# A change to a kernel

A Trainium2 kernel in raw Bass. Each change is traced through the code before it is run; then its result is given, and at the end why.

## The inputs

From the reference program:

~~~python
kernel_name = 'mk_macaron_d1_jaxref_r8_652b7c'
~~~

The reference program's inputs, by name, type and shape:

~~~text
L0_attn_x: float32 [2, 512, 512]
L0_attn_Wq: float32 [4096, 512]
L0_attn_Wk: float32 [1024, 512]
L0_attn_Wv: float32 [1024, 512]
L0_attn_Wo: float32 [512, 4096]
L0_attn_q_norm_w: float32 [128]
L0_attn_k_norm_w: float32 [128]
L0_ffn_gate_w: float32 [1792, 512]
L0_ffn_gate_su: float32 [1792, 4]
L0_ffn_gate_sv: float32 [4, 512]
L0_ffn_up_w: float32 [1792, 512]
L0_ffn_up_su: float32 [1792, 4]
L0_ffn_up_sv: float32 [4, 512]
L0_ffn_down_w: float32 [512, 1792]
L0_ffn_down_su: float32 [512, 4]
L0_ffn_down_sv: float32 [4, 1792]
~~~

## The kernel

This version passes the check below. Parts that the changes do not touch are left out, as marked.

~~~python
import itertools
from collections import namedtuple
from contextlib import ExitStack
import numpy as np
import concourse.bass as bass
from concourse import mybir
F32, F32R, I32 = mybir.dt.float32, mybir.dt.float32r, mybir.dt.int32
ALU = mybir.AluOpType
ACT = mybir.ActivationFunctionType
AX = mybir.AxisListType
P = 128
BANKS = 8
B, S, DM = 2, 512, 512
KC = DM // P
TB = S // P
H, HKV, HD = 32, 8, 128
G = H // HKV
QKVW = (G + 2) * HD
HALF = QKVW // 2
FI = 1792
R = 4
CH = 2
STACK = 2 * 4 * R
# ... lines 24 to 36 left out
assert FFN_W == KC * QKVW == 8 * HALF and G * DM <= FFN_W
SEVEN = {1: ("a11", "b11", "y"), 2: ("a12", "b21", "x"), 6: ("s2", "t2", "y"), 5: ("s1", "t1", "z"),
         7: ("s3", "t3", "y"), 4: ("a22", "t4", "y"), 3: ("s4", "b22", "z")}
Y_BANKS, Z_BANKS = range(0, 2), range(2, 4)
PLAIN = (0, STEPS - 1), (0,)
A = ("a11", "a12", "a21", "a22")
MIXES = ("t1", "t2", "t3", "t4")
GATED = ((0, 0), (1, 1), (1, 0), (0, 1))
# ... lines 45 to 50 stand in the diff
FIRST_PAIRED = SEVEN_FROM * B * TB
SEVEN_QKV = {1: ("a11", "b11"), 2: ("a12", "b21"), 6: ("s2", "t2"), 5: ("s1", "t1"), 7: ("s3", "t3"), 4: ("a22", "t4"),
             3: ("s4", "b22")}
QKV_ROOMS = 7
# ... lines 55 to 61 stand in the diff
    with ExitStack() as ctx:
        def sb(name, shape, dt=F32, stack=ctx):
            return stack.enter_context(nc.sbuf_tensor(name, [P, *shape], dt))
        def semaphore(name):
            return ctx.enter_context(nc.semaphore(name))
        full = [semaphore(f"full{i}") for i in range(BANKS)]
        evac = [semaphore(f"evac{i}") for i in range(BANKS)]
        banks = [ctx.enter_context(nc.psum_tensor(f"bank{i}", [P, 512], F32)) for i in range(BANKS)]
        x_in = [semaphore(f"x_in{t}") for t in range(B * TB)]
        fix_in, norm_in, x_out = semaphore("fix_in"), semaphore("norm_in"), semaphore("x_out")
        w_in = {k: semaphore(f"w_in_{k}") for k in (*KINDS, "qkv", "o")}
        x_kept = semaphore("x_kept")
        ring_in, ring_out = ([semaphore(f"ring_{n}{i}") for i in range(2)] for n in ("in", "out"))
        w_out = {k: semaphore(f"w_out_{k}") for k in KINDS}
        fac_in = {k: semaphore(f"fac_in_{k}") for k in KINDS}
        fix_hi, fac_hi, ffn_hi, qkv_hi, o_hi = (semaphore(f"{n}_hi") for n in ("fix", "fac", "ffn", "qkv", "o"))
        xn_hi, d_hi_done, kT_hi_done, qT_hi_done, probT_hi_done, oT_hi_done = (
            semaphore(f"{n}_hi_done") for n in ("xn", "d", "kT", "qT", "probT", "oT"))
        token_sums_hi = semaphore("token_sums_hi")
        rows_copied, v_hi_done, exp_done, prob_done = (semaphore(n) for n in ("rows_copied", "v_hi_done", "exp_done", "prob_done"))
        prob_shared = semaphore("prob_shared")
        fix_lo, fac_lo, ffn_lo, qkv_lo, o_lo = (semaphore(f"{n}_lo") for n in ("fix", "fac", "ffn", "qkv", "o"))
        xn_pool_done = semaphore("xn_pool_done")
        whole_pair_done, token_sums_done, token_sums_lo, qkv_mixed, v_lo_done = (
            semaphore(n) for n in ("whole_pair_done", "token_sums_done", "token_sums_lo", "qkv_mixed", "v_lo_done"))
# ... lines 87 to 92 stand in the diff
            semaphore(n) for n in ("xn_done", "d_done", "sums_done", "root_done", "ln_root_done", "inverse_done", "own"))
        xr, token_sums = [], []
        for u in range(PAIRS):
            with ExitStack() as before:
                xr += [sb(f"x_rows{2 * u + n}", [DM], F32, before) for n in range(2)]
                if u == 0:
                    fix_all = sb("fix", [2 * DM], F32R, before)
                elif u == 1:
                    fac_raw = {k: sb(f"fac_raw_{k}", [2 * P], F32, before)[0:STACK, :] for k in KINDS}
                elif u == 2:
                    fac_all = {k: sb(f"fac_{k}", [2 * P], F32R, before) for k in KINDS}
            sum_h = sb(f"sum_h{u}", [4, 2 * P], F32R)
# ... lines 105 to 110 stand in the diff
        norm_ws, w_product, q_scale = sb("norm_ws", [2]), sb("w_product", [1]), sb("q_scale", [HKV])
        stats, mv = sb("stats", [B * TB, 6]), sb("mv", [B * TB, 2])
# ... lines 113 to 116 left out
        bias = sb("bias", [G, S])
# ... lines 118 to 154 left out
        v_h, v_l = sb("v_h", [B, TB, HD], F32R), sb("v_l", [B, TB, HD], F32R)
# ... lines 156 to 158 left out
        prob = sb("prob", [G, S])
        probT_h, probT_l = sb("probT_h", [TB, G, P], F32R), sb("probT_l", [TB, G, P], F32R)
        oT_h, oT_l = sb("oT_h", [G, P], F32R), sb("oT_l", [G, P], F32R)
# ... lines 162 to 171 left out
        qkv_raw.update(t1=xn_flat[:, 0:2 * HALF], t2=xn_flat[:, 2 * HALF:4 * HALF], t3=qkv_raw["b12"], t4=xn_flat[:, 2 * HALF:4 * HALF])
        pair_whole = [xn_flat[:, n * KC * 2 * P:(n + 1) * KC * 2 * P].rearrange("p (k c) -> p k c", k=KC) for n in range(2)]
        def unit(n):
            g, bi = divmod(n, B * TB)
            return g, *divmod(bi, TB)
# ... lines 177 to 212 left out
        def sevens(p, s):
            return sum(seven(*at) for at in itertools.product(range(2), range(STEPS)) if at <= (p, s))
        def xn_nth(L, b, t):
            return (L * B + b) * TB + t
# ... lines 217 to 219 left out
        MIX_ORDER = (0, 2, 1, 3)
        def mixed_tokens(p, at):
            return mixes[p][2][:, at, :, :]
        QKV_SPLITS = [(g, block) for g in range(HKV) for block in QKV_BLOCKS[g]]
        QKV_WHEN = ({2: ("b11", "b21"), 3: ("b12", "b22")},
                    {2: ("b11", "b21"), 3: ("t2", "t1"), 4: ("t3", "t4", "b22")})
        QKV_MIX_WHEN = {3: ("t1", "t2", "t3"), 4: ("t4",)}
        QKV_MIXES = [(g, block) for g in range(SEVEN_FROM, HKV) for block in ("t1", "t2", "t3", "t4")]
        def qkv_nth(g, block):
            return QKV_SPLITS.index((g, block))
        def qkv_place(g, block):
            at = QKV_BLOCKS[g][block]
            return qkv_h[at], qkv_l[at]
        def in_halves(n):
            return unit(n)[2] == 0 and 0 < n < UNITS - LEAD
        def paired(n):
            return FIRST_PAIRED <= n < UNITS
        def last_with(g, block):
            last = (g + 1) * B * TB - 1
            if g < SEVEN_FROM:
                return results["left" if block in ("b11", "b21") else "right", last]
# ... lines 241 to 250 stand in the diff
            return G // 2 if n in SHARED else G
        results = {}
        def tensor_program():
# ... lines 254 to 268 left out
            def scale_weights(s, kind):
                pe.wait_ge(fac_lo, SCALES.index((s, kind)) + 1)
# ... lines 271 to 283 left out
            def turn_normed(L, b, blocks=range(TB)):
                for t in blocks:
                    if (L, b, t) in XN_POOL:
                        pe.wait_ge(xn_pool_done, XN_POOL.index((L, b, t)) + 1)
                    else:
                        pe.wait_ge(xn_done, XN_DVE.index((L, b, t)) + 1)
# ... lines 290 to 293 left out
            def gate_up(p, s, c, b, halves=(0, 1)):
                _, w_h, w_l = room[p]
                pe.wait_ge(ffn_lo, split_nth(p, s, A[2 * c + 1]) + 1)
                turned = results["xn", 2 * p, b, TB - 1]
# ... lines 298 to 307 left out
            def first_gate_up(p):
                _, w_h, w_l = room[p]
                two = [result("gate_up", p, 0, 0, 0, half) for half in range(2)]
# ... lines 311 to 319 left out
                for part, (w_part, t_part) in enumerate(((w_h, xnT_lo), (w_l, xnT_hi))):
                    if part == 0:
                        turned = results["xn", 2 * p, 0, TB - 1]
# ... lines 323 to 458 left out
            def project(n, part):
                g, b, t = unit(n)
                if g == 0:
                    turned = results["xn", 1, b, t]
# ... lines 463 to 537 left out
            def turn_probabilities(n):
                for j in range(unit(n)[2] + 1):
                    r, bank = result("turn_prob", n, j)
                    for h in range(G):
                        if j == 0 and h < own_heads(n):
                            pe.wait_ge(prob_done, sum(own_heads(u) for u in range(n)) + h + 1)
                        elif j == 0:
                            pe.wait_ge(prob_shared, sum(G - own_heads(u) for u in range(n)) + h - own_heads(n) + 1)
                        last = pe.transpose(bank[:, h * P:(h + 1) * P], prob[:, h, j * P:(j + 1) * P], ident[:, :])
                    last.then_inc(full[r.bank], 1)
            def weigh_values(n):
                _, b, i = unit(n)
                if paired(n):
                    pe.wait_ge(v_lo_done, n - FIRST_PAIRED + 1)
                else:
# ... lines 553 to 567 stand in the diff
                weighed = results["values", n]
                pe.wait_ge(evac[weighed.bank], weighed.nth)
                r, bank = result("out", n)
                for h in range(G):
                    if n % (B * TB) == 0:
                        pe.wait_ge(o_lo, g * G + h + 1)
                    last = matmul3(bank[:, :], (oT_h[:, h, :], oT_l[:, h, :]), (o_h[:, h, :], o_l[:, h, :]), h == 0, h == G - 1)
                last.then_inc(full[r.bank], 1)
            def slot(n):
                ahead = n + LEAD
                first, second = paired(ahead) and n % 2 == 0, paired(ahead) and n % 2 == 1
                if ahead == FIRST_PAIRED:
                    rotation[0] = range(1, BANKS)
                scores(n)
                if ahead >= UNITS:
                    if ahead > UNITS:
                        project_out(n - 2)
                    if n + 1 < UNITS:
                        turn_rows(n + 1)
# ... lines 587 to 594 stand in the diff
                elif second:
                    product_qkv(ahead - 1, 5)
                    product_qkv(ahead - 1, 7)
                elif ahead < UNITS:
                    project(ahead, "left")
# ... lines 600 to 613 stand in the diff
            pe.wait_ge(ident_done, 2)
            turn_normed(0, 0)
# ... lines 616 to 636 left out
        def scalar_program():
            def load_first():
                act.dma_start(lo_rows, factor_lo).then_inc(fix_in, 16)
                act.dma_start(fac_raw["gu0"], ffn_fac[0, 0]).then_inc(fac_in["gu0"], 16)
# ... lines 641 to 671 left out
            def turn_normed(L, b, blocks=range(TB)):
                for t in blocks:
# ... lines 674 to 676 left out
                    turned = banks[r.bank][:, :].rearrange("p (k c) -> p k c", k=KC)
# ... lines 678 to 819 left out
            def split_qkv(g, *blocks):
                for block in blocks:
                    if block[0] == "t":
                        act.wait_ge(qkv_mixed, QKV_MIXES.index((g, block)) + 1)
                    else:
                        act.wait_ge(w_in["qkv"], 16 * (g + 1))
                    before = [(g0, b0) for g0 in range(g) for b0, at in QKV_BLOCKS[g0].items() if at == QKV_BLOCKS[g][block]]
                    if before:
                        r = last_with(*before[-1])
                        act.wait_ge(full[r.bank], r.nth)
                    act.copy(qkv_place(g, block)[0], qkv_raw[block]).then_inc(qkv_hi, 1)
# ... lines 831 to 834 left out
            def split_o(g, chunks):
                act.wait_ge(w_in["o"], 16 * (g + 1))
                if g:
                    r = results["out", g * B * TB - 1]
                    act.wait_ge(full[r.bank], r.nth)
                for k in chunks:
                    act.copy(o_h[:, k, :], o_raw[:, k, :]).then_inc(o_hi, 1)
# ... lines 842 to 865 left out
            def values_hi(n):
                for u, m in ((n, 3), (n + 1, 5)):
# ... lines 868 to 870 left out
                    act.copy(v_h[:, b, t, :], rows[:, u % LEAD, G + 1, :]).then_inc(v_hi_done, 1)
# ... lines 872 to 883 left out
            def turn_keys(n):
# ... lines 885 to 887 left out
                act.copy(kT_h[:, t * P:(t + 1) * P], banks[r.bank][:, 0:P]).then_inc(kT_hi_done, 1)
# ... lines 889 to 897 left out
            def probabilities(n):
                keys = (unit(n)[2] + 1) * P
                act.wait_ge(inverse_done, n + 1)
                for h in range(own_heads(n)):
                    p = prob[:, h, 0:keys]
                    act.activation(p, p, ACT.Copy, scale=inverse[:, h:h + 1]).then_inc(prob_done, 1)
            def turn_probabilities(n, blocks=None):
                for j in blocks or range(unit(n)[2] + 1):
# ... lines 906 to 914 stand in the diff
                if n == UNITS - LEAD:
                    turn_rows(n + 1)
# ... lines 917 to 919 left out
                weigh_values(n - 1)
                turn_probabilities(n)
# ... lines 922 to 928 left out
            def slot(n):
                g, at = divmod(n, B * TB)
                if n >= UNITS - LEAD:
                    late_slot(n)
# ... lines 933 to 940 stand in the diff
                probabilities(n)
                ahead = n + LEAD
                if ahead < FIRST_PAIRED:
# ... lines 944 to 947 left out
                    turn_rows(n + 1)
                if n % 2 == 0 and paired(n + 2):
                    values_hi(n + 2)
                if ahead < FIRST_PAIRED:
                    project_right(ahead)
                splits = QKV_WHEN[g + 1 >= SEVEN_FROM].get(at, ()) if g < HKV - 1 else ()
                behind = g + 1 == SEVEN_FROM and at == 3
                if not behind:
                    split_qkv(g + 1, *splits)
                if 0 <= n - LEAD - 1 < PAIRS:
                    token_sums_round(n - LEAD - 1)
                if n == 0:
                    turn_probabilities(n)
                if at == 0:
# ... lines 962 to 968 stand in the diff
                if behind:
                    split_qkv(g + 1, *splits)
            load_first()
            act.wait_ge(fix_in, 32)
            act.wait_ge(zeroed, 1 + NK)
# ... lines 974 to 998 left out
        def vector_program():
# ... lines 1000 to 1088 left out
            def add_up(p, s, c, b, half):
                silu, d, _, _ = gated[p]
                at = GATED.index((c, b))
                m, before = {0: (2, 1), 1: (5, 7), 3: (3, 6)}[at]
# ... lines 1093 to 1123 left out
            def mix_tokens(p, *ats):
                b12, b22 = whole[:, 0:2, :], whole[:, 2:4, :]
                b11, t2, _, b21 = (mixed_tokens(p, at) for at in range(4))
                for at in ats:
# ... lines 1128 to 1134 left out
                    left, right = ((b12, b11), (b22, b11), (b22, b12), (b21, t2))[at]
# ... lines 1136 to 1222 left out
            def from_ffn_to_attention():
# ... lines 1224 to 1239 left out
                dve.wait_ge(q_scale_done, 1 + HKV)
# ... lines 1241 to 1244 left out
            def values_lo(n):
# ... lines 1246 to 1248 left out
                dve.tensor_tensor(v_l[:, b, t, :], banks[r.bank][:, HALF - HD:HALF], v_h[:, b, t, :].bitcast(F32),
                                  ALU.subtract).then_inc(evac[r.bank], 1)
# ... lines 1251 to 1261 left out
            def turn_rows(n):
# ... lines 1263 to 1267 left out
                dve.scalar_tensor_tensor(qT_l[:, :, :], banks[r.bank][:, :].rearrange("p (h q) -> p h q", h=G), q_scale[:, g:g + 1],
                                         qT_h[:, :, :].bitcast(F32), ALU.mult, ALU.subtract).then_inc(evac[r.bank], 1)
                if not keys_first(n):
                    turn_keys(n)
            def turn_keys(n):
                t = unit(n)[2]
                r = results["turn_k", n]
                cols = slice(t * P, (t + 1) * P)
                dve.wait_ge(kT_hi_done, n + 1)
                dve.tensor_tensor(kT_l[:, cols], banks[r.bank][:, 0:P], kT_h[:, cols].bitcast(F32), ALU.subtract).then_inc(evac[r.bank], 1)
# ... lines 1278 to 1283 stand in the diff
                        dve.wait_ge(full[r.bank], r.nth)
                        rests = banks[r.bank][:, :].rearrange("p (h m c) -> p h m c", h=2, m=2)[:, :, 1, :]
                        own_step(dve.tensor_tensor(prob[:, h:h + 2, 0:P], rests, bias[:, h:h + 2, S - P:S], ALU.add))
                    for h in range(G):
                        r = two[h // 2]
                        if h == 0:
                            own_wait()
                        last = dve.tensor_tensor_reduce(prob[:, h, 0:P], banks[r.bank][:, h % 2 * 2 * P:h % 2 * 2 * P + P],
# ... lines 1292 to 1303 left out
            def probabilities(n):
                keys = (unit(n)[2] + 1) * P
                dve.wait_ge(inverse_done, n + 1)
                for h in range(own_heads(n), G):
                    p = prob[:, h, 0:keys]
                    dve.tensor_scalar(p, p, inverse[:, h:h + 1], None, ALU.mult).then_inc(prob_shared, 1)
            def turn_probabilities(n, blocks=None):
                for j in blocks or range(unit(n)[2] + 1):
                    r = results["turn_prob", n, j]
# ... lines 1313 to 1321 stand in the diff
                g, b, t = unit(n)
                r = results["out", n]
                row = x_ring[:, n % 2, :]
                dve.wait_ge(ring_in[n % 2], 16 * (n // 2 + 1))
                dve.wait_ge(full[r.bank], r.nth)
                dve.tensor_tensor(row if g < HKV - 1 else xr[b * TB + t][:, :], banks[r.bank][:, :], row, ALU.add).then_inc(evac[r.bank], 1)
# ... lines 1328 to 1371 left out
            def slot(n):
# ... lines 1373 to 1375 left out
                    return
                scores(n)
# ... lines 1378 to 1385 stand in the diff
                between = in_halves(n)
# ... lines 1387 to 1394 stand in the diff
                if turn_first:
                    turn_rows(n + 1)
# ... lines 1397 to 1401 left out
                    turn_rows(n + 1)
                if n == 0:
# ... lines 1404 to 1416 stand in the diff
                statistics(t)
            normal_roots(0, 0)
            normalize(0, 0)
# ... lines 1420 to 1423 left out
            for t in range(TB, B * TB):
# ... lines 1425 to 1447 left out
        def pool_program():
            def rest(lo, raw, hi):
                return pool.tensor_tensor(lo, raw, hi.bitcast(F32), ALU.subtract)
            def stack_factors(s, kind):
                pool.wait_ge(fac_hi, SCALES.index((s, kind)) + 1)
                rest(fac[kind], fac_raw[kind], fac[kind]).then_inc(fac_lo, 1)
# ... lines 1454 to 1458 left out
            def mix_weights(p, s, first=True, second=True):
# ... lines 1460 to 1471 left out
                before = 4 * sevens(p, s) - 4
# ... lines 1473 to 1495 left out
            def split_qkv(g, *blocks):
                for block in blocks:
                    h, l = qkv_place(g, block)
                    pool.wait_ge(qkv_hi, qkv_nth(g, block) + 1)
                    rest(l, qkv_raw[block], h).then_inc(qkv_lo, 1)
            def mix_qkv(g, *blocks):
                for block in blocks:
                    if block == "t1":
                        pool.wait_ge(w_in["qkv"], 16 * (g + 1))
                        pool.wait_ge(token_sums_done, 4 * PAIRS)
                        pool.wait_ge(qkv_lo, qkv_nth(g, "b11"))
                        if g > SEVEN_FROM:
                            pool.wait_ge(qkv_lo, qkv_nth(g - 1, "t4") + 1)
                    elif block == "t4":
                        pool.wait_ge(qkv_lo, qkv_nth(g, "t2") + 1)
                    else:
                        pool.wait_ge(qkv_mixed, QKV_MIXES.index((g, "t1")) + 1)
                    left, right = {"t1": ("b12", "b11"), "t2": ("b22", "t1"), "t3": ("b22", "b12"), "t4": ("b21", "t2")}[block]
                    pool.tensor_tensor(qkv_raw[block], qkv_raw[left], qkv_raw[right], ALU.subtract).then_inc(qkv_mixed, 1)
            def sum_tokens(u):
                b, t = divmod(2 * u, TB)
                turned = results["xn", 1, B - 1, TB - 1]
                pool.wait_ge(evac[turned.bank], turned.nth)
                pool.wait_ge(x_kept, 16 * B * TB)
                whole_pair = pair_whole[u % 2]
                if u > 1:
                    pool.wait_ge(token_sums_done, 4 * (u - 1))
# ... lines 1523 to 1528 left out
                pool.tensor_tensor(s1, a21, a22, ALU.add).then_inc(token_sums_done, 1)
                pool.tensor_tensor(s3, a11, a21, ALU.subtract).then_inc(token_sums_done, 1)
                pool.wait_ge(token_sums_done, 4 * u + 1)
                pool.tensor_tensor(s2, s1, a11, ALU.subtract).then_inc(token_sums_done, 1)
                pool.wait_ge(token_sums_done, 4 * u + 3)
                pool.tensor_tensor(s4, a12, s2, ALU.subtract).then_inc(token_sums_done, 1)
            def token_sums_rest(u):
                pool.wait_ge(token_sums_hi, u + 1)
                rest(token_sums[u][2][:, :, :], token_sums[u][0][:, :, :], token_sums[u][1][:, :, :]).then_inc(token_sums_lo, 1)
            def values_lo(n):
                for u in (n, n + 1):
# ... lines 1540 to 1545 stand in the diff
                    rest(o_l[:, k, :], o_raw[:, k, :], o_h[:, k, :]).then_inc(o_lo, 1)
            def square_rows(n):
                if paired(n):
# ... lines 1549 to 1556 left out
            def norm_rows(n):
                pool.wait_ge(root_done, n // 2 + 1)
                row = rows[:, n % LEAD, 0:G + 1, :]
                by = row_root[:, n % 2, :].unsqueeze(2).to_broadcast([P, G + 1, HD])
                pool.tensor_tensor(row, row, by, ALU.mult).then_inc(rows_normed, 1)
            def slot(n):
                g, at = divmod(n, B * TB)
                if at == 1:
                    split_o(g, range(G))
                ahead = n + LEAD
                if n % 2 == 0 and paired(n + 2):
                    square_rows(n + 2)
                    square_rows(n + 3)
                mixes_now = QKV_MIX_WHEN.get(at, ()) if SEVEN_FROM <= g + 1 < HKV else ()
# ... lines 1571 to 1576 left out
                if ahead < FIRST_PAIRED:
                    square_rows(ahead)
                elif ahead >= UNITS and n < UNITS - 1:
                    if n == UNITS - 4:
                        pool.wait_ge(prob_shared, G // 2)
                        norm_rows(n + 3)
                    if n == UNITS - 3:
                        normalize(2, 0)
                    split(1, 0, *(("a11", "a12"), ("a21", "a22"), ("d0", "d1"))[ahead - UNITS])
                if at == 3:
                    mix_qkv(g + 1, *mixes_now)
                if g < HKV - 1:
                    split_qkv(g + 1, *QKV_WHEN[g + 1 >= SEVEN_FROM].get(at, ()))
                if 0 <= n - LEAD - 1 < PAIRS:
# ... lines 1591 to 1596 stand in the diff
                    stack_factors(s + 1, "gu1")
                stack_factors(s, "down")
            def ffn(p):
# ... lines 1600 to 1676 left out
        def sync_program():
# ... lines 1678 to 1686 left out
            def load_ffn(s, kind):
                if s:
                    wait_for_room(0, s, kind)
                    sp.wait_ge(w_out[kind], 16 * s)
                cols = slice(START[kind], START[kind] + COLS[kind])
                sp.dma_start(early_room[0][:, cols], ffn_w[s, :, cols]).then_inc(w_in[kind], 16)
            def keep_scaled(s, kind):
                r = results["scale", s, kind, 1]
                sp.wait_ge(evac[r.bank], r.nth)
                cols = slice(START[kind], START[kind] + COLS[kind])
                sp.dma_start(scaled[s, :, cols], early_room[0][:, cols]).then_inc(w_out[kind], 16)
            def load_scaled(s, kind):
                if s:
                    wait_for_room(1, s, kind)
                sp.wait_ge(w_out[kind], 16 * (s + 1))
                cols = slice(START[kind], START[kind] + COLS[kind])
                sp.dma_start(late_room[0][:, cols], scaled[s, :, cols]).then_inc(w_in[kind], 16)
            def load_qkv(g):
                if g:
                    sp.wait_ge(o_lo, g * G)
                else:
                    r = results["product", 0, STEPS - 2, 4, 1]
                    sp.wait_ge(full[r.bank], r.nth)
                sp.dma_start(late_room[0][:, :], w_qkv[g]).then_inc(w_in["qkv"], 16)
            def keep_rows(b):
                for t in range(TB):
                    r = results["down", 0, STEPS - 1, b, t]
                    sp.wait_ge(evac[r.bank], r.nth)
                    sp.dma_start(x_between[b * TB + t], xr[b * TB + t][:, :]).then_inc(x_kept, 16)
                if b == B - 1:
                    sp.wait_ge(x_kept, 16 * B * TB)
            def ring_store(n):
                g, b, t = unit(n)
                r = results["out", n]
                sp.wait_ge(evac[r.bank], r.nth)
                if g < HKV - 1:
                    sp.dma_start(x_between[b * TB + t], x_ring[:, n % 2, :]).then_inc(ring_out[n % 2], 16)
            def ring_load(n):
                g, b, t = unit(n)
# ... lines 1726 to 1731 stand in the diff
            sp.dma_start(fix_raw, ffn_fix).then_inc(fix_in, 16)
            for t in range(TB - 1):
                sp.dma_start(xr[t][:, :], x_rows[t]).then_inc(x_in[t], 16)
            for kind in KINDS[1:]:
                sp.dma_start(fac_raw[kind], ffn_fac[0, KINDS.index(kind)]).then_inc(fac_in[kind], 16)
            for t in range(TB):
                sp.wait_ge(x_in[t], 16)
# ... lines 1739 to 1741 left out
            for t in range(TB, B * TB):
                sp.dma_start(xr[t][:, :], x_rows[t]).then_inc(x_in[t], 16)
            sp.dma_start(norm_ws[:, :], norm_w).then_inc(norm_in, 16)
# ... lines 1745 to 1778 left out
            keep_rows(1)
            for n in range(2):
                ring_load(n)
            for n in range(UNITS):
                g, at = divmod(n, B * TB)
                if at == 1:
                    if g < HKV - 1:
                        load_qkv(g + 1)
                    else:
# ... lines 1788 to 1799 stand in the diff
                load_scaled(s, "down")
            for b in range(B):
                for t in range(TB):
# ... lines 1803 to 1805 left out
                    sp.wait_ge(evac[r.bank], r.nth)
                    sp.dma_start(out_rows[b * TB + t], xr[b * TB + t][:, :]).then_inc(x_out, 16)
            for half in range(2):
                r = results["down", 1, STEPS - 1, B - 1, TB - 1, half]
                cols = slice(half * DM // 2, (half + 1) * DM // 2)
                sp.wait_ge(evac[r.bank], r.nth)
                sp.dma_start(out_rows[B * TB - 1][:, cols], xr[B * TB - 1][:, cols]).then_inc(x_out, 16)
            sp.wait_ge(x_out, 16 * (B * TB + 1))
# ... lines 1814 to 1818 left out
def kernel(**inputs):
# ... lines 1820 to 1828 left out
    ffn_w = np.concatenate([gate_up[:, c] for c in range(CH)] + [down[:, c] for c in range(CH)], axis=2)
    su_g, su_u = (a[f"ffn_{n}_su"].T.reshape(R, STEPS, CH, P) for n in ("gate", "up"))
    sv_d = a["ffn_down_sv"].reshape(R, STEPS, CH * P)
    half = STACK // 2
    ffn_fac = np.zeros((STEPS, CH + 1, STACK, 2 * P), np.float32)
# ... lines 1834 to 1838 left out
    ffn_fix = np.zeros((STACK, 2 * DM), np.float32)
    ffn_fix[:half, :DM], ffn_fix[half:, :DM] = (np.tile(a[f"ffn_{n}_sv"], (half // R, 1)) for n in ("gate", "up"))
    ffn_fix[:half, DM:] = np.tile(a["ffn_down_su"].T, (half // R, 1))
    place = np.arange(STACK) % half // R
    factor_lo = np.stack([place // 2, place % 2], axis=1).astype(np.float32)
    q = a["attn_Wq"].T.reshape(KC, P, HKV, G * HD)
    k, v = (a[f"attn_{n}"].T.reshape(KC, P, HKV, HD) for n in ("Wk", "Wv"))
    w_qkv = np.concatenate([q, k, v], axis=3).reshape(2, KC // 2, P, HKV, 2, HALF).transpose(3, 2, 0, 4, 1, 5).reshape(HKV, P, KC * QKVW)
    w_o = a["attn_Wo"].T.reshape(HKV, G, P, DM).transpose(0, 2, 1, 3).reshape(HKV, P, G * DM)
    norm_w = np.stack([a["attn_q_norm_w"], a["attn_k_norm_w"]], axis=1)
    arrays = {"x": a["attn_x"], "ffn_w": ffn_w, "ffn_fac": ffn_fac, "ffn_fix": ffn_fix, "factor_lo": factor_lo,
              "w_qkv": w_qkv, "w_o": w_o, "norm_w": norm_w}
    arrays = {name: np.ascontiguousarray(v) for name, v in arrays.items()}
    nc = bacc.Bacc("TRN2", target_bir_lowering=False, num_devices=1, dynamic_dma_scratch_size=4096)
    args = [nc.dram_tensor(name, v.shape, mybir.dt.from_np(v.dtype), kind="ExternalInput").ap() for name, v in arrays.items()]
# ... lines 1854 to 1858 stand in the diff
~~~

## The check

Each version is built for the chip and then run in the instruction-level simulator with its race detector on. The run must end, and the outputs must be finite and agree with the reference within bounds. A version can fail by a data race, a semaphore race, a deadlock, NaN or inf, wrong values, a read of memory that it has not written, or a refusal by the build. The simulator fills memory that was never written with NaN and refuses most reads of bytes that still belong to an earlier tile.

## Change 1, to the kernel above

~~~diff
--- before.py
+++ after.py
@@ -45,6 +45,9 @@
 UNITS = HKV * B * TB
 LEAD = 4
 SHARED = UNITS - 3, UNITS - 1
+SQ = 32
+SQS = P // SQ
+BLOCKED = range(12, UNITS - 8)
 PAIRS = B * TB // 2
 LEFT_HEADS = HALF // HD
 SEVEN_FROM = 2
@@ -55,7 +58,7 @@
 QKV_BLOCKS = ([dict(b11=0, b12=1, b21=2, b22=3), dict(b11=4, b21=5, b12=6, b22=3)]
               + [dict(b11=0, b21=2, t2=1, t1=4, t3=5, t4=6, b22=3)] * (HKV - SEVEN_FROM))
 Result = namedtuple("Result", "bank nth")
-def build(nc, scaled, x_between, x, ffn_w, ffn_fac, ffn_fix, factor_lo, w_qkv, w_o, norm_w, out):
+def build(nc, scaled, x_between, prob_turns, x, ffn_w, ffn_fac, ffn_fix, factor_lo, w_qkv, w_o, norm_w, out):
     pe, act, dve, pool, sp = nc.tensor, nc.scalar, nc.vector, nc.gpsimd, nc.sync
     x_rows = x.rearrange("b (t p) c -> (b t) p c", p=P)
     out_rows = out.rearrange("b (t p) c -> (b t) p c", p=P)
@@ -87,6 +90,8 @@
         squares_done, rows_normed, bias_done, q_scale_done, ident_done, zeroed = (
             semaphore(n) for n in ("squares_done", "rows_normed", "bias_done", "q_scale_done", "ident_done", "zeroed"))
         weights_mixed, whole_done = semaphore("weights_mixed"), semaphore("whole_done")
+        prob_blocked, prob_away, prob_back = (semaphore(f"prob_{n}") for n in ("blocked", "away", "back"))
+        turned_hi, turned_rest, turned_rest_pool = (semaphore(f"turned_{n}") for n in ("hi", "rest", "rest_pool"))
         mix_done, mix_hi_done, mix_lo_done, silu_done, product_done = (
             semaphore(n) for n in ("mix_done", "mix_hi_done", "mix_lo_done", "silu_done", "product_done"))
         xn_done, d_done, sums_done, root_done, ln_root_done, inverse_done, own = (
@@ -105,6 +110,8 @@
             with ExitStack() as before:
                 sum_f = sb(f"sum{u}", [4, 2 * P], F32, before)
             token_sums.append((sum_f, sum_h, sb(f"sum_l{u}", [4, 2 * P], F32R)))
+        with ExitStack() as before:
+            squares_in = [sb(f"squares_in{n}", [KC, B * S], F32, before) for n in range(2)]
         xnT_hi, xnT_lo = sb("xnT_hi", [KC, B * S], F32R), sb("xnT_lo", [KC, B * S], F32R)
         xn = sb("xn", [TB, DM])
         ident = sb("ident", [P])
@@ -241,10 +248,26 @@
             m = next(m for m, (_, b) in SEVEN_QKV.items() if b == block)
             return results["seven", last - 1, m]
         def probT_nth(n, j):
-            turns = sum(unit(u)[2] + 1 for u in range(n))
-            return turns + j
+            return turns_until(n) + j
         def keys_first(n):
             return n >= UNITS - 2
+        def blocks(n):
+            return unit(n)[2] + 1
+        def blocked_nth(n):
+            return BLOCKED.index(n)
+        def blocks_until(n):
+            return sum(blocks(u) for u in BLOCKED if u < n)
+        def turns_until(n):
+            return sum(blocks(u) for u in range(n) if u not in BLOCKED)
+        def weighed_in(n):
+            return [u for u in (n - 2, n - 1) if u >= 0 and u + (2 if u in BLOCKED else 1) == n]
+        def square_room(j):
+            free = squares_in[j // 2][:, j % 2, :].rearrange("p (u two c) -> p u two c", u=PAIRS, two=2)
+            return free[:, :, 1, :]
+        def turned(part, n):
+            return part[:, :, :, :].rearrange("p j h q -> p (j h q)")[:, 0:blocks(n) * G * P]
+        def by_heads(part):
+            return part[:, :, :].rearrange("p h (a t) -> p a h t", t=SQ)
         def tail(p, s, b, t):
             return (p, s, b, t) == (1, STEPS - 1, B - 1, TB - 1)
         def own_heads(n):
@@ -553,15 +576,27 @@
                     values = results["right", n]
                     pe.wait_ge(evac[values.bank], values.nth)
                 r, bank = result("values", n)
-                turned = [p_part[:, j, :, :].rearrange("p h q -> p (h q)") for j in range(i + 1) for p_part in (probT_h, probT_l)]
+                if n in BLOCKED:
+                    p_h, p_l = (turned(part, n).rearrange("p (a j c) -> p j a c", a=SQS, j=i + 1) for part in (probT_h, probT_l))
+                    pe.wait_ge(turned_hi, blocked_nth(n) + 1)
+                    for j in range(i + 1):
+                        pe.matmul(bank[:, :], v_h[:, b, j, :], p_h[:, j, :, :], start=j == 0, stop=False)
+                        pe.matmul(bank[:, :], v_l[:, b, j, :], p_h[:, j, :, :], start=False, stop=False)
+                    pe.wait_ge(turned_rest, blocked_nth(n) + 1)
+                    pe.wait_ge(turned_rest_pool, blocked_nth(n) + 1)
+                    for j in range(i + 1):
+                        last = pe.matmul(bank[:, :], v_h[:, b, j, :], p_l[:, j, :, :], start=False, stop=j == i)
+                    last.then_inc(full[r.bank], 1)
+                    return
+                whole_turns = [p_part[:, j, :, :].rearrange("p h q -> p (h q)") for j in range(i + 1) for p_part in (probT_h, probT_l)]
                 for j in range(i + 1):
                     pe.wait_ge(probT_hi_done, probT_nth(n, j) + 1)
-                    pe.matmul(bank[:, :], v_h[:, b, j, :], turned[2 * j], start=j == 0, stop=False)
-                    pe.matmul(bank[:, :], v_l[:, b, j, :], turned[2 * j], start=False, stop=False)
+                    pe.matmul(bank[:, :], v_h[:, b, j, :], whole_turns[2 * j], start=j == 0, stop=False)
+                    pe.matmul(bank[:, :], v_l[:, b, j, :], whole_turns[2 * j], start=False, stop=False)
                 for j in range(i + 1):
                     r_turned = results["turn_prob", n, j]
                     pe.wait_ge(evac[r_turned.bank], r_turned.nth)
-                    last = pe.matmul(bank[:, :], v_h[:, b, j, :], turned[2 * j + 1], start=False, stop=j == i)
+                    last = pe.matmul(bank[:, :], v_h[:, b, j, :], whole_turns[2 * j + 1], start=False, stop=j == i)
                 last.then_inc(full[r.bank], 1)
             def project_out(n):
                 g = unit(n)[0]
@@ -587,8 +622,8 @@
                     weigh_values(n - 1)
                     turn_probabilities(n)
                     return
-                if n:
-                    weigh_values(n - 1)
+                for u in weighed_in(n):
+                    weigh_values(u)
                 if first:
                     product_qkv(ahead, 1)
                     product_qkv(ahead, 2)
@@ -600,14 +635,15 @@
                 turn_rows(n + 1)
                 if ahead < FIRST_PAIRED:
                     project(ahead, "right")
-                if n:
-                    project_out(n - 1)
+                for u in weighed_in(n):
+                    project_out(u)
                 if first:
                     product_qkv(ahead, 6)
                 elif second:
                     product_qkv(ahead - 1, 4)
                     product_qkv(ahead - 1, 3)
-                turn_probabilities(n)
+                if n not in BLOCKED:
+                    turn_probabilities(n)
                 if ahead == UNITS - 1:
                     rotation[0] = range(BANKS)
             scale_weights(0, "gu0")
@@ -906,9 +942,15 @@
                     r = results["turn_prob", n, j]
                     act.wait_ge(full[r.bank], r.nth)
                     act.copy(probT_h[:, j, :, :], banks[r.bank][:, :].rearrange("p (h q) -> p h q", h=G)).then_inc(probT_hi_done, 1)
+            def round_turned(n):
+                act.wait_ge(prob_back, 16 * SQS * (blocked_nth(n) + 1))
+                act.copy(turned(probT_h, n), turned(probT_l, n).bitcast(F32)).then_inc(turned_hi, 1)
             def weigh_values(n):
                 r = results["values", n]
                 act.wait_ge(full[r.bank], r.nth)
+                if n in BLOCKED:
+                    act.copy(by_heads(oT_h), banks[r.bank][:, :].rearrange("p (a h t) -> p a h t", a=SQS, h=G)).then_inc(oT_hi_done, 1)
+                    return
                 act.copy(oT_h[:, :, :], banks[r.bank][:, :].rearrange("p (h q) -> p h q", h=G)).then_inc(oT_hi_done, 1)
             def late_slot(n):
                 exponentials(n, range(G))
@@ -933,8 +975,8 @@
                     return
                 soon = G // 2 if unit(n)[2] == 1 else G
                 exponentials(n, range(soon))
-                if n:
-                    weigh_values(n - 1)
+                for u in weighed_in(n):
+                    weigh_values(u)
                 exponentials(n, range(soon, G))
                 if n == 0:
                     turn_rows(n + 1)
@@ -962,7 +1004,9 @@
                     split_o(g, (0, 1))
                 if paired(ahead):
                     take_sum(ahead, 6) if n % 2 == 0 else take_left(ahead - 1)
-                if n:
+                if n - 1 in BLOCKED:
+                    round_turned(n - 1)
+                if n and n not in BLOCKED:
                     turn_probabilities(n)
                 if at == 0:
                     split_o(g, (2, 3))
@@ -1278,6 +1322,8 @@
             def scores(n):
                 g, _, i = unit(n)
                 keys = (i + 1) * P
+                if n - 1 in BLOCKED:
+                    dve.wait_ge(prob_blocked, blocks_until(n))
                 if in_halves(n):
                     two = [results["scores", n, h] for h in range(0, G, 2)]
                     for h, r in zip(range(0, G, 2), two):
@@ -1313,9 +1359,29 @@
                     dve.wait_ge(probT_hi_done, probT_nth(n, j) + 1)
                     dve.tensor_tensor(probT_l[:, j, :, :], banks[r.bank][:, :].rearrange("p (h q) -> p h q", h=G),
                                       probT_h[:, j, :, :].bitcast(F32), ALU.subtract).then_inc(evac[r.bank], 1)
+            def block_probabilities(n):
+                if n == BLOCKED[0]:
+                    last = results["right", FIRST_PAIRED - 1]
+                    dve.wait_ge(full[last.bank], last.nth)
+                    dve.wait_ge(token_sums_done, 4 * PAIRS)
+                else:
+                    dve.wait_ge(prob_away, 16 * blocks_until(n))
+                dve.wait_ge(prob_done, sum(own_heads(u) for u in range(n + 1)))
+                for j in range(blocks(n)):
+                    squares = prob[:, :, j * P:(j + 1) * P].rearrange("p h (b k) -> p b h k", k=SQ)
+                    dve.transpose(square_room(j).rearrange("p b (h t) -> p b h t", t=SQ), squares).then_inc(prob_blocked, 1)
+            def turned_lo(n):
+                dve.wait_ge(turned_hi, blocked_nth(n) + 1)
+                half = blocks(n) * G * P // 2
+                rests = turned(probT_l, n)[:, 0:half]
+                dve.tensor_tensor(rests, rests.bitcast(F32), turned(probT_h, n)[:, 0:half].bitcast(F32), ALU.subtract).then_inc(turned_rest, 1)
             def weigh_values(n):
                 r = results["values", n]
                 dve.wait_ge(oT_hi_done, n + 1)
+                if n in BLOCKED:
+                    dve.tensor_tensor(by_heads(oT_l), banks[r.bank][:, :].rearrange("p (a h t) -> p a h t", a=SQS, h=G),
+                                      by_heads(oT_h).bitcast(F32), ALU.subtract).then_inc(evac[r.bank], 1)
+                    return
                 dve.tensor_tensor(oT_l[:, :, :], banks[r.bank][:, :].rearrange("p (h q) -> p h q", h=G), oT_h[:, :, :].bitcast(F32),
                                   ALU.subtract).then_inc(evac[r.bank], 1)
             def project_out(n):
@@ -1378,8 +1444,8 @@
                 if ahead - 1 < FIRST_PAIRED:
                     sum_squares(ahead - 1)
                 first = unit(n)[2] == 1
-                if n and first:
-                    weigh_values(n - 1)
+                for u in weighed_in(n) if first else ():
+                    weigh_values(u)
                 if n == UNITS - 5:
                     output_statistics(UNITS - 8)
                     output_statistics(UNITS - 7)
@@ -1387,8 +1453,8 @@
                 for u in (n + 2, n + 3) if n % 2 == 0 and paired(n + 2) and between else ():
                     sum_squares(u)
                 invert_sums(n)
-                if n and not first:
-                    weigh_values(n - 1)
+                for u in () if first else weighed_in(n):
+                    weigh_values(u)
                 for u in (n + 2, n + 3) if n % 2 == 0 and paired(n + 2) and not between else ():
                     sum_squares(u)
                 turn_first = n in (0, FIRST_PAIRED - LEAD)
@@ -1404,13 +1470,17 @@
                     turn_probabilities(n)
                 if ahead < FIRST_PAIRED:
                     values_lo(ahead)
-                if n:
-                    project_out(n - 1)
+                for u in weighed_in(n):
+                    project_out(u)
                 if n == UNITS - 5:
                     output_statistics(UNITS - 6)
                 if paired(ahead) and n % 2:
                     add_products(ahead - 1, 3)
-                if n:
+                if n in BLOCKED:
+                    block_probabilities(n)
+                if n - 1 in BLOCKED:
+                    turned_lo(n - 1)
+                if n and n not in BLOCKED:
                     turn_probabilities(n)
             for t in range(TB):
                 dve.wait_ge(x_in[t], 16)
@@ -1540,6 +1610,11 @@
                     _, b, t = unit(u)
                     pool.wait_ge(v_hi_done, u + 1)
                     rest(v_l[:, b, t, :], rows[:, u % LEAD, G + 1, :], v_h[:, b, t, :]).then_inc(v_lo_done, 1)
+            def turned_lo(n):
+                pool.wait_ge(turned_hi, blocked_nth(n) + 1)
+                all_of_it = blocks(n) * G * P
+                rests = turned(probT_l, n)[:, all_of_it // 2:all_of_it]
+                rest(rests, rests.bitcast(F32), turned(probT_h, n)[:, all_of_it // 2:all_of_it]).then_inc(turned_rest_pool, 1)
             def split_o(g, chunks):
                 for k in chunks:
                     pool.wait_ge(o_hi, g * G + k + 1)
@@ -1591,6 +1666,8 @@
                     token_sums_rest(n - LEAD - 1)
                 if 0 <= n - LEAD < PAIRS:
                     sum_tokens(n - LEAD)
+                if n - 1 in BLOCKED:
+                    turned_lo(n - 1)
             def stack_ahead(s):
                 if seven(0, s):
                     stack_factors(s + 1, "gu0")
@@ -1726,6 +1803,23 @@
                 if n > 1 and unit(n - 2)[0] < HKV - 1:
                     sp.wait_ge(ring_out[n % 2], 16 * (n // 2))
                 sp.dma_start(x_ring[:, n % 2, :], x_between[b * TB + t]).then_inc(ring_in[n % 2], 16)
+            def away(n):
+                return prob_turns[blocked_nth(n) % 2][:, 0:blocks(n) * G * P]
+            def send_probabilities(n):
+                nth = blocked_nth(n)
+                if nth > 1:
+                    sp.wait_ge(prob_back, 16 * SQS * (nth - 1))
+                for j in range(blocks(n)):
+                    sp.wait_ge(prob_blocked, blocks_until(n) + j + 1)
+                    rows_of = away(n).rearrange("p (b j c) -> p b j c", b=SQS, j=blocks(n))
+                    sp.dma_start(rows_of[:, :, j, :], square_room(j)).then_inc(prob_away, 16)
+            def fetch_turned(n):
+                sp.wait_ge(prob_away, 16 * blocks_until(n + 1))
+                before = results["values", n - 1]
+                sp.wait_ge(full[before.bank], before.nth)
+                for b in range(SQS):
+                    sp.dma_start(turned(probT_l, n)[b * SQ:(b + 1) * SQ, :].bitcast(F32).rearrange("k (a c) -> k a c", a=SQS),
+                                 away(n).rearrange("(a k) (b c) -> b k a c", a=SQS, b=SQS)[b]).then_inc(prob_back, 16)
             def load_o(g):
                 sp.wait_ge(qkv_lo, sum(len(blocks) for blocks in QKV_BLOCKS[:g + 1]))
                 sp.dma_start(late_room[0][:, 0:G * DM], w_o[g]).then_inc(w_in["o"], 16)
@@ -1788,12 +1882,16 @@
                         sp.wait_ge(o_lo, HKV * G)
                         for kind in KINDS:
                             load_scaled(0, kind)
+                if n - 1 in BLOCKED:
+                    fetch_turned(n - 1)
                 if at == 6 and g < HKV - 1:
                     load_o(g + 1)
-                if n:
-                    ring_store(n - 1)
-                if n and n + 1 < UNITS:
-                    ring_load(n + 1)
+                for u in weighed_in(n):
+                    ring_store(u)
+                    if u < UNITS - 2:
+                        ring_load(u + 2)
+                if n in BLOCKED:
+                    send_probabilities(n)
             for s in range(1, STEPS):
                 load_scaled(s, "gu0")
                 load_scaled(s, "gu1")
@@ -1854,5 +1952,6 @@
     args.append(nc.dram_tensor("y", (B, S, DM), F32, kind="ExternalOutput").ap())
     scaled = nc.dram_tensor("scaled", (STEPS, P, FFN_W), F32, kind="Internal").ap()
     x_between = nc.dram_tensor("x_between", (B * TB, P, DM), F32, kind="Internal").ap()
-    build(nc, scaled, x_between, *args)
+    prob_turns = nc.dram_tensor("prob_turns", (2, P, TB * G * P), F32, kind="Internal").ap()
+    build(nc, scaled, x_between, prob_turns, *args)
     return run_bass_kernel_spmd(nc, [arrays], core_ids=[0]).results[0]["y"]
~~~

### Trace

1. Hunks, in order.
- Constants: `SQ` = 32, `SQS` = 4, `BLOCKED = range(12, UNITS - 8)`.
- `build` gains `prob_turns`, and there are six new semaphores: `prob_blocked`, `prob_away`, `prob_back`, `turned_hi`, `turned_rest`, `turned_rest_pool`.
- `squares_in` is two [4, 1024] F32 tensors, freed before `xnT_hi` and `xnT_lo` are allocated.
- Helpers: `blocks`, `blocks_until`, `turns_until`, `weighed_in`, `square_room`, `turned`, `by_heads`.
- PE: `weigh_values` has a blocked branch; the slot weighs and projects `weighed_in(n)`, and transposes only if n is not blocked.
- ACT: `round_turned`, a blocked `oT_h` copy, and the new slot order.
- DVE: a `prob_blocked` wait in `scores`, then `block_probabilities`, `turned_lo`, and the new slot order.
- Pool: `turned_lo` for the second half of `probT_l`.
- SP: `send_probabilities`, `fetch_turned`, and ring traffic driven by `weighed_in`.
- Host: a DRAM tensor `prob_turns` of (2, 128, 2048).

2. Numbers. `UNITS` = 8·2·4 = 64, so `BLOCKED` is 12..55. `FIRST_PAIRED` = 2·8 = 16. Late slots start at n = 60. `weighed_in(12)` = [11], `(13)` = [], `(14)` = [12], `(30)` = [28], `(56)` = [54], `(57)` = [55, 56], `(58)` = [57]. No unit is skipped or doubled, but slot 57 holds two.

3. Is `square_room` really free? `free[:, :, 1, :]` of `squares_in[j // 2][:, j % 2, :]` covers k rows 0 and 1 and the second token block of each pair, in the bytes of `xnT_hi` or `xnT_lo`. By the sums (s1 = a21 + a22, s3 = a11 - a21) that is the a21 corner, and `SEVEN_QKV` names a11, a12, a22 and s1..s4, never a21. Its last readers are the "right" projection of unit 15 and `sum_tokens`. `block_probabilities(12)` waits for `full` of `results["right", FIRST_PAIRED - 1]` and for `token_sums_done` at 16. Both readers are covered.

4. Layout. The Trainium skill says the VectorE transpose works on 32×32 blocks. Input `p b h k`, [128, 4, 4, 32], becomes partition a·32+k, columns (b, h, t). Sending stores row (a k), columns (b j c). Fetch b puts `b k a c` on partitions b·32+k, columns (a j c), each side [32, 4, blocks·128]. The matmul takes `p j a c`, 512 columns, so the bank holds (a, h, t), and `by_heads` maps `h (a t)` to `a h t`. Keys, queries and heads agree. The skill does not say whether a [128, 4, 128] moving operand may face a [128, 512] output; the element counts agree.

5. `prob` reuse. `scores(n)` waits for `prob_blocked` at `blocks_until(n)`. For n = 13 that is blocks(12) = 1; for n = 14 it is 1 + 2 = 3. The transposes of the previous unit have then finished reading. `prob_done` is awaited before they start. The guard also fires at n = 56, since 55 is blocked.

6. `prob_away`. At SP slot n, `fetch_turned(n - 1)` waits for 16·`blocks_until(n)`, exactly all sends issued so far, because `send_probabilities(n)` comes later in the slot. DVE waits for the same total before its new transposes. A full total leaves no partial mix of DMA completions.

7. `prob_back`. Could increments of a later fetch meet an earlier wait? Fetch index i+1 waits for `full` of values of the previous unit; PE's values matmuls there wait for `turned_hi` at i+1; ACT raised that after `prob_back` reached 64·(i+1). So later increments start only after the earlier total was reached. The send's wait for 64·(nth-1) is already met by then, and the room parity is safe as well.

8. Reuse of `probT_l` and `probT_h` inside the blocked run. `fetch_turned(n)` waits for `results["values", n - 1]`, PE's last reader of both parts. `round_turned` follows the fetch, so `probT_h` inherits that order. At entry, fetch of 12 waits for values of 11. Entry and middle trips hold.

9. Ring. Slot 14 stores 12 and loads 14; slot 12 stores 11 and loads 13; slot 57 stores 55, loads 57, stores 56, loads 58. DVE's `project_out(n - 2)` finds its row loaded by slot n-2. No cycle appears: SP's send in slot n waits for DVE work that comes after `project_out(n - 2)`, and of SP's sends that work waits only for earlier ones.

10. Exit from the run, slot 56. What protects unit 55's turned probabilities until they are weighed? ACT runs `round_turned(n - 1)`, writing all 2048 columns of `probT_h` for 55. Then `if n and n not in BLOCKED: turn_probabilities(n)` holds for 56, and ACT copies into `probT_h[:, 0, :, :]`, columns 0..511. Its only new wait is `act.wait_ge(full[r.bank], r.nth)` on the `turn_prob` of 56.

11. PE order: slot 56 weighs `weighed_in(56)` = [54], then runs `turn_probabilities(56)`. Values of 55 come in slot 57. The signal that releases ACT's copy is raised before PE issues the matmuls reading `turned(probT_h, 55)`. In the (a j c) layout with 4 blocks, columns 0..511 are all of a = 0. For the turned probabilities those matmuls wait only for `turned_hi` at 44, raised before the overwriting copy. Nothing orders copy and read.

12. DVE has the same hole: `turned_lo(55)` and then `turn_probabilities(56)` subtract into `probT_l[:, 0, :, :]`, which PE still needs for 55. It waits for `probT_hi_done`, never for values of 55.

13. Slot 57 has a second one. PE issues `weigh_values(55)`, `weigh_values(56)`, then `project_out(55)`. ACT copies 55 into `oT_h` and then 56 into the same `oT_h`, waiting only for `full` of values 56, which PE raises before `project_out(55)` reads `oT_h`. DVE's subtraction for 55 reads `oT_h` after `oT_hi_done` at 56 and is equally unordered with ACT's second copy. Before the change a single unit was weighed and projected per slot.

14. Forecast. Entry and steady state look sound, and no hang or unwritten read shows up to slot 56. At the exit, unit 55 is weighed one slot after unit 56's transposed probabilities are written over it, with no semaphore between. The read that should come first is issued after the signal that frees the writer, so the conflict is present on every schedule. The `oT_h` overwrite in slot 57 is next. Finite wrong values would follow, but the race detector should report the unordered accesses first.

Verdict before the run: it fails with a data race (chance of passing: 4 in 100).

### Result

The version deadlocked.

~~~text
DeadlockException: Deadlock detected!
simulate(): machine quiescent with 33 timeline(s) still parked — deadlock:
  core 0 I-12390: parked on SemWait { wait: SyncWait { sync_type: semaphore, id: 182, ant_name: Some("turned_hi"), wait_mode: sem_ge_imm, wait_value: Some(4), wait_reg: None }, receive_overhead_ns: 7 }
  core 0 I-15418: parked on SemWait { wait: SyncWait { sync_type: semaphore, id: 182, ant_name: Some("turned_hi"), wait_mode: sem_ge_imm, wait_value: Some(4), wait_reg: None }, receive_overhead_ns: 35 }
  core 0 I-16469: parked on SemWait { wait: SyncWait { sync_type: semaphore, id: 164, ant_name: Some("o_lo"), wait_mode: sem_ge_imm, wait_value: Some(12), wait_reg: None }, receive_overhead_ns: 0 }
[cut]
~~~

## Why change 1 failed

Another version passed the same check. Against the failing version (the hunks that bear on the fault; 2 others are left out):

~~~diff
--- before.py
+++ after.py
@@ -47,7 +47,7 @@
 SHARED = UNITS - 3, UNITS - 1
 SQ = 32
 SQS = P // SQ
-BLOCKED = range(12, UNITS - 8)
+BLOCKED = range(12, UNITS - 11)
 PAIRS = B * TB // 2
 LEFT_HEADS = HALF // HD
 SEVEN_FROM = 2
@@ -260,7 +261,11 @@
         def turns_until(n):
             return sum(blocks(u) for u in range(n) if u not in BLOCKED)
         def weighed_in(n):
-            return [u for u in (n - 2, n - 1) if u >= 0 and u + (2 if u in BLOCKED else 1) == n]
+            return [u for u in (n - 2, n - 1) if u >= 0 and u + (2 if u in BLOCKED[:-1] else 1) == n and u != BLOCKED[-1]]
+        def out_late(g):
+            return g * B * TB - 1 in BLOCKED
+        def qkv_when(g):
+            return QKV_WHEN[0 if g < SEVEN_FROM else 2 if out_late(g - 1) else 1]
         def square_room(j):
             free = squares_in[j // 2][:, j % 2, :].rearrange("p (u two c) -> p u two c", u=PAIRS, two=2)
             return free[:, :, 1, :]
@@ -642,8 +647,12 @@
                 elif second:
                     product_qkv(ahead - 1, 4)
                     product_qkv(ahead - 1, 3)
+                if n - 1 == BLOCKED[-1]:
+                    weigh_values(n - 1)
                 if n not in BLOCKED:
                     turn_probabilities(n)
+                if n - 1 == BLOCKED[-1]:
+                    project_out(n - 1)
                 if ahead == UNITS - 1:
                     rotation[0] = range(BANKS)
             scale_weights(0, "gu0")
@@ -1000,16 +1009,20 @@
                     token_sums_round(n - LEAD - 1)
                 if n == 0:
                     turn_probabilities(n)
-                if at == 0:
+                if at == 0 and not out_late(g):
                     split_o(g, (0, 1))
                 if paired(ahead):
                     take_sum(ahead, 6) if n % 2 == 0 else take_left(ahead - 1)
                 if n - 1 in BLOCKED:
                     round_turned(n - 1)
+                if n - 1 == BLOCKED[-1]:
+                    weigh_values(n - 1)
                 if n and n not in BLOCKED:
                     turn_probabilities(n)
-                if at == 0:
+                if at == 0 and not out_late(g):
                     split_o(g, (2, 3))
+                if at == 1 and out_late(g):
+                    split_o(g, range(G))
                 if behind:
                     split_qkv(g + 1, *splits)
             load_first()
@@ -1480,8 +1493,12 @@
                     block_probabilities(n)
                 if n - 1 in BLOCKED:
                     turned_lo(n - 1)
+                if n - 1 == BLOCKED[-1]:
+                    weigh_values(n - 1)
                 if n and n not in BLOCKED:
                     turn_probabilities(n)
+                if n - 1 == BLOCKED[-1]:
+                    project_out(n - 1)
             for t in range(TB):
                 dve.wait_ge(x_in[t], 16)
                 statistics(t)
@@ -1636,7 +1653,7 @@
                 pool.tensor_tensor(row, row, by, ALU.mult).then_inc(rows_normed, 1)
             def slot(n):
                 g, at = divmod(n, B * TB)
-                if at == 1:
+                if at == 1 and not out_late(g):
                     split_o(g, range(G))
                 ahead = n + LEAD
                 if n % 2 == 0 and paired(n + 2):
@@ -1658,16 +1675,21 @@
                     if n == UNITS - 3:
                         normalize(2, 0)
                     split(1, 0, *(("a11", "a12"), ("a21", "a22"), ("d0", "d1"))[ahead - UNITS])
+                splits = qkv_when(g + 1).get(at, ()) if g < HKV - 1 else ()
                 if at == 3:
+                    split_qkv(g + 1, *(block for block in splits if block[0] == "b"))
                     mix_qkv(g + 1, *mixes_now)
-                if g < HKV - 1:
-                    split_qkv(g + 1, *QKV_WHEN[g + 1 >= SEVEN_FROM].get(at, ()))
+                    split_qkv(g + 1, *(block for block in splits if block[0] == "t"))
+                else:
+                    split_qkv(g + 1, *splits)
                 if 0 <= n - LEAD - 1 < PAIRS:
                     token_sums_rest(n - LEAD - 1)
                 if 0 <= n - LEAD < PAIRS:
                     sum_tokens(n - LEAD)
                 if n - 1 in BLOCKED:
                     turned_lo(n - 1)
+                if at == 1 and out_late(g):
+                    split_o(g, range(G))
             def stack_ahead(s):
                 if seven(0, s):
                     stack_factors(s + 1, "gu0")
@@ -1875,18 +1897,18 @@
                 ring_load(n)
             for n in range(UNITS):
                 g, at = divmod(n, B * TB)
-                if at == 1:
+                if n - 1 in BLOCKED:
+                    fetch_turned(n - 1)
+                if at == 1 + out_late(g):
                     if g < HKV - 1:
                         load_qkv(g + 1)
                     else:
                         sp.wait_ge(o_lo, HKV * G)
                         for kind in KINDS:
                             load_scaled(0, kind)
-                if n - 1 in BLOCKED:
-                    fetch_turned(n - 1)
                 if at == 6 and g < HKV - 1:
                     load_o(g + 1)
-                for u in weighed_in(n):
+                for u in [BLOCKED[-1]] * (n - 2 == BLOCKED[-1]) + weighed_in(n):
                     ring_store(u)
                     if u < UNITS - 2:
                         ring_load(u + 2)
~~~

The cycle closes at the first group boundary inside `BLOCKED`, units 15 and 16. In slot 16 `at == 0`, so ACT runs `split_o(2, (0, 1))` before `round_turned(15)`. `split_o` takes `r = results["out", g * B * TB - 1]`, the output of unit 15, and waits for its bank's `full`. The change moved that output: `weighed_in(16)` is [14] and `weighed_in(17)` is [15]. In slot 17 PE's `weigh_values(15)` waits for `turned_hi` at `blocked_nth(15) + 1` = 4, and only `round_turned(15)`, behind ACT's blocked wait, raises it.

Two printed lines wait for `turned_hi` 4, likely two of PE, DVE and Pool. The `o_lo` 12 wait fits SP's `load_qkv(3)`, since 3·4 = 12; PE would stop at 9 first. ACT's own wait is not in the printed part.

The repair cures the cycle. With `out_late(g)`, ACT splits the weights at `at == 1`, after `round_turned`. Pool's `split_o` moves behind `turned_lo`, and SP fetches before `load_qkv`, which moves to `at == 2`. In SP's old order `load_qkv(3)` would hold `fetch_turned(16)`, and with it `round_turned(16)` and the later split whose `o_lo` it awaits, which is a new cycle; whether Pool's old order would close one too turns on lines left out.

The rule comes from the code, with the Trainium skill's PSUM page: ScalarE's queue is strict FIFO. The wait can never be met, so a chip would hang too (not run).

The trace in hindsight. No step visited `split_o`. Step 9 closed with "No cycle appears" after following only ring and send traffic. Step 2 listed `weighed_in` and found no unit skipped or doubled, but never asked who waits for `results["out", ...]` of a unit whose projection now comes one slot later. The printed ACT code held the answer: `split_o` waits for unit g·8 - 1, and in the slot it stands above the added `round_turned(n - 1)`. Putting n = 16 through that order closes the cycle by hand.

Step 9's "No cycle appears" and step 14's "Entry and steady state look sound" and "no hang ... shows up to slot 56" are therefore false. So are its "present on every schedule" and the verdict of a data race: the run stops before slot 56. The hazards of steps 10 to 13 stand in the code, but no run reached them. The passing version lacks both. Its last blocked unit is 52, and PE weighs it in slot 53 before `turn_probabilities(53)`. ACT and DVE handle 52 there, separately from 51, and `project_out(52)` follows, so slot 54 takes only 53.

To carry over. When a change delays a result by one slot, list every wait on that result on all engines, and run the boundary case to see whether an in-order queue now holds that wait ahead of the instruction that lets the result be made.
